# A change to a kernel

A Trainium2 kernel in raw Bass. Each change is traced through the code before it is run; then its result is given, and at the end why.

## The inputs

The reference program's inputs, by name, type and shape:

~~~text
dense_ctx: float32 [2048, 16]
ids: int32 [2048, 39]
tbl_0: float32 [125000, 16]
tbl_1: float32 [125000, 16]
tbl_2: float32 [125000, 16]
tbl_3: float32 [125000, 16]
tbl_4: float32 [1250, 16]
tbl_5: float32 [125000, 16]
tbl_6: float32 [1250, 16]
tbl_7: float32 [1000, 16]
tbl_8: float32 [1000, 16]
tbl_9: float32 [12500, 16]
tbl_10: float32 [125000, 16]
tbl_11: float32 [12500, 16]
tbl_12: float32 [1000, 16]
tbl_13: float32 [1250, 16]
tbl_14: float32 [1000, 16]
tbl_15: float32 [125000, 16]
tbl_16: float32 [1000, 16]
tbl_17: float32 [1250, 16]
tbl_18: float32 [12500, 16]
tbl_19: float32 [1250, 16]
tbl_20: float32 [1250, 16]
tbl_21: float32 [125000, 16]
tbl_22: float32 [12500, 16]
tbl_23: float32 [1000, 16]
tbl_24: float32 [125000, 16]
tbl_25: float32 [125000, 16]
tbl_26: float32 [12500, 16]
tbl_27: float32 [1250, 16]
tbl_28: float32 [1250, 16]
tbl_29: float32 [1000, 16]
tbl_30: float32 [125000, 16]
tbl_31: float32 [1000, 16]
tbl_32: float32 [1250, 16]
tbl_33: float32 [125000, 16]
tbl_34: float32 [1000, 16]
tbl_35: float32 [1000, 16]
tbl_36: float32 [1250, 16]
tbl_37: float32 [125000, 16]
tbl_38: float32 [1250, 16]
W_top1: float32 [272, 512]
b_top1: float32 [512]
W_top2: float32 [512, 256]
b_top2: float32 [256]
W_top3: float32 [256, 1]
L0_rec_W0: float32 [1521, 128]
L0_rec_W1: float32 [2496, 128]
L0_rec_W2: float32 [2496, 128]
L0_rec_b0: float32 [128]
L0_rec_b1: float32 [128]
L0_rec_b2: float32 [128]
~~~

## The kernel

This version passes the check below.

~~~python
from contextlib import ExitStack
from functools import partial
import numpy as np
import concourse.bass as bass
from concourse import mybir
F32 = mybir.dt.float32
F32R = mybir.dt.float32r
I32 = mybir.dt.int32
ALU = mybir.AluOpType
ACT = mybir.ActivationFunctionType
AX = mybir.AxisListType
P = 128
BATCH = 2048
FIELDS = 39
DIM = 16
TILES = BATCH // P
DB = 4
BPT = DIM // DB
BLOCKS = TILES * BPT
COLS = DB * P
LAYER = 128
HIDDEN = LAYER // 2
DELTAS = 3
OFFSETS = FIELDS // 2 + 1
K0 = -(-OFFSETS // DELTAS)
ROWS0 = FIELDS * DELTAS
FQ = 4
GB = 32
KF = -(-FIELDS // FQ)
NG = HIDDEN // GB
XROWS = FIELDS + K0 * DELTAS - 1
PAIR = 2
SG = KF // PAIR
KINDS = ("N" * -(-K0 // PAIR), "PNDPDPPNPN", "PNDPDPPNPN")
SLOTS = tuple(len(k) for k in KINDS)
WHOLE_W = [(layer, i) for layer in (1, 2) for i in range(SLOTS[layer]) if KINDS[layer][i] == "N"]
SPLIT_W = [(layer, i) for layer in (1, 2) for i in range(SLOTS[layer]) if KINDS[layer][i] != "N"]
N_RING = 8
RAW_RING = 2
P_RING = 4
D_RING = 4
GATHERS = (11, 10, 10, 8)
SCR = 4
XC = 2
READ0_AFTER, READ1_AFTER = (7,9,9), (7,9,9)
READ_X_AFTER = 7
DENSE = 16
H1, H2 = 512, 256
M1, M2 = H1 // P, H2 // P
CHUNKS = BATCH // COLS
assert SLOTS[1] == SLOTS[2] == NG * SG and KF % PAIR == 0 and BPT == 4 and SCR == BPT
assert sum(GATHERS) == FIELDS
def slots_before(kinds, layer, m, i=0):
    s0, s1, s2 = (sum(k in kinds for k in KINDS[n]) for n in range(3))
    within = sum(k in kinds for k in KINDS[layer][:i])
    peeled = isinstance(m, int)
    step = s0 + s1 + s2
    first = 2 * s0 + s1
    last = first + step * (BLOCKS - 2)
    if layer == 0:
        return (m * s0 if peeled and m < 2 else m * step + (first - 2 * step)) + within
    if layer == 1:
        if peeled and m in (0, BLOCKS - 1):
            return (2 * s0 if m == 0 else last) + within
        return m * step + (first - step + s0 + within)
    if peeled and m >= BLOCKS - 2:
        return last + s1 + (m - (BLOCKS - 2)) * s2 + within
    return m * step + (first + s0 + s1 + within)
for _kinds, _ring, _size in (("N", N_RING, 1), ("P", RAW_RING, 1), ("P", P_RING, 1), ("D", D_RING, PAIR)):
    assert BPT * _size * sum(k in _kinds for ks in KINDS for k in ks) % _ring == 0
def vector_order(layer):
    tiles = [(i, k) for i in range(SLOTS[layer]) if KINDS[layer][i] == "D" for k in range(PAIR)]
    order, open_tile = [], None
    for i in range(SLOTS[layer]):
        if KINDS[layer][i] == "D":
            continue
        order.append(("slot", i))
        if open_tile:
            order.append(("rest", *open_tile))
            open_tile = None
        if tiles and tiles[0][0] <= i + 1:
            open_tile = tiles.pop(0)
            order.append(("mult", *open_tile))
    if open_tile:
        order.append(("rest", *open_tile))
    assert not tiles and order[-1] == ("slot", SLOTS[layer] - 1)
    return order
def group_index(layer, m):
    peeled = isinstance(m, int)
    if layer == 0:
        return m if peeled and m < 2 else m * 3 - 3
    if layer == 1:
        if peeled and m == 0:
            return 2
        return 3 * m if peeled and m == BLOCKS - 1 else m * 3 + 1
    if peeled and m >= BLOCKS - 2:
        return 3 * (BLOCKS - 1) + 1 + (m - (BLOCKS - 2))
    return m * 3 + 5
def build(nc, ids, tables, dense_t, w0a, w0b, w_whole, w_split, b_cin, wt1, bt1, wt2, bt2, wt3, y):
    with ExitStack() as ctx:
        def sb(name, shape, dt=F32):
            return ctx.enter_context(nc.sbuf_tensor(name, shape, dt))
        def ps(name, shape):
            return ctx.enter_context(nc.psum_tensor(name, shape, F32))
        def sem(name):
            return ctx.enter_context(nc.semaphore(name))
        x_scratch = nc.dram_tensor("x_scratch", (SCR, XROWS, COLS), F32)
        z_scratch = nc.dram_tensor("z_scratch", (2, P, BATCH), F32)
        ids_tile = sb("ids_tile", [P, FIELDS], I32)
        emb = sb("emb", [P, FIELDS * DIM])
        emb_rep = sb("emb_rep", [P, DIM, ROWS0])
        ident = sb("ident", [P, P])
        x_t = sb("x_t", [ROWS0, COLS])
        x_shift = sb("x_shift", [P, K0, COLS])
        x_copy = sb("x_copy", [P, XC, KF, COLS])
        prod = sb("prod", [P, N_RING + RAW_RING, PAIR, COLS])
        p_hi = sb("p_hi", [P, P_RING, PAIR, COLS], F32R)
        p_lo = sb("p_lo", [P, P_RING, PAIR, COLS], F32R)
        d_hi = sb("d_hi", [P, D_RING, COLS], F32R)
        d_lo = sb("d_lo", [P, D_RING, COLS], F32R)
        w0_sb = sb("w0_sb", [ROWS0, K0, LAYER])
        w_sb = sb("w_sb", [P, len(WHOLE_W), PAIR, LAYER])
        w_hi = sb("w_hi", [P, len(SPLIT_W), PAIR, LAYER], F32R)
        w_lo = sb("w_lo", [P, len(SPLIT_W), PAIR, LAYER], F32R)
        w_staged = x_copy[:, 1, :, :].rearrange("p k c -> p (k c)")[:, 0:len(SPLIT_W) * PAIR * LAYER]
        b_sb = sb("b_sb", [P, 3])
        direct01 = sb("direct01", [P, 2, COLS])
        direct2 = sb("direct2", [P, COLS])
        part01 = sb("part01", [P, BPT, P])
        part2 = sb("part2", [P, BPT, P])
        z01 = sb("z01", [P, P])
        z2 = sb("z2", [P, P])
        bt1_sb = sb("bt1_sb", [P, M1])
        bt2_sb = sb("bt2_sb", [P, M2])
        wt3_sb = sb("wt3_sb", [P, M2])
        z_all = x_copy[:, 0, 0:2 * CHUNKS, :].rearrange("p (k c) n -> p k c n", k=2)
        h1 = x_copy[:, 1, 0:2 * M1, :].rearrange("p (a m) n -> p a m n", a=2)
        h2 = prod[:, 0:2, :, :]
        y_sb = prod[0:1, 2:4, :, :].rearrange("p a b n -> p (a b) n")
        shift_flat = x_shift[:, :, :].rearrange("p k n -> p (k n)")
        wt1_z = shift_flat[:, 0:2 * H1].rearrange("p (k n) -> p k n", k=2)
        wt1_d = shift_flat[0:DENSE, 2 * H1:3 * H1]
        dense_sb = shift_flat[0:DENSE, 3 * H1:3 * H1 + BATCH]
        wt2_sb = emb_rep[:, :, :].rearrange("p d f -> p (d f)")[:, 0:M1 * H2].rearrange("p (k n) -> p k n", k=M1)
        x_rep = ps("x_rep", [ROWS0, COLS])
        hid = [ps(f"hid{layer}", [P, NG, COLS]) for layer in (1, 2)]
        acc = ps("acc", [P, 2, COLS])
        stage = ps("stage", [P, COLS])
        ids_loaded = sem("ids_loaded")
        w_loaded = sem("w_loaded")
        mlp_w_loaded = sem("mlp_w_loaded")
        w0_summed = sem("w0_summed")
        w_rounded = sem("w_rounded")
        w_parted = sem("w_parted")
        ident_zeroed = sem("ident_zeroed")
        ident_ready = sem("ident_ready")
        gathers_begun = sem("gathers_begun")
        gathered = sem("gathered")
        emb_copied = sem("emb_copied")
        transposed = sem("transposed")
        x_t_ready = sem("x_t_ready")
        scratch_written = sem("scratch_written")
        shift_loaded = sem("shift_loaded")
        copy_loaded = [sem(f"copy_loaded{i}") for i in range(SG)]
        prod_ready = sem("prod_ready")
        whole_used = sem("whole_used")
        hi_ready = sem("hi_ready")
        lo_ready = sem("lo_ready")
        split_used = sem("split_used")
        tile_staged = sem("tile_staged")
        tile_hi = sem("tile_hi")
        tile_lo = sem("tile_lo")
        tile_used = sem("tile_used")
        group_read = sem("group_read")
        hidden_ready = [sem(f"hidden_ready{layer}") for layer in (1, 2)]
        reduced = sem("reduced")
        parts01 = sem("parts01")
        parts2 = sem("parts2")
        z01_ready = sem("z01_ready")
        z2_ready = sem("z2_ready")
        z_written = sem("z_written")
        z_loaded = sem("z_loaded")
        last_z_loaded = sem("last_z_loaded")
        mlp1_done = sem("mlp1_done")
        mlp2_done = sem("mlp2_done")
        mlp3_done = sem("mlp3_done")
        h1_ready = sem("h1_ready")
        h2_ready = sem("h2_ready")
        y_ready = sem("y_ready")
        y_written = sem("y_written")
        block = ctx.enter_context(nc.Block())
        def prod_at(layer, r, i):
            if KINDS[layer][i] == "N":
                return slots_before("N", layer, r, i) % N_RING
            return N_RING + slots_before("P", layer, r, i) % RAW_RING
        def wait_multiplied(eng, layer, m, slot):
            if KINDS[layer][slot] == "D":
                eng.wait_ge(tile_staged, slots_before("D", layer, m, slot + 1) * PAIR)
            else:
                eng.wait_ge(prod_ready, slots_before("NP", layer, m, slot + 1))
        def wait_contracted(eng, layer, m, slot):
            kind = KINDS[layer][slot]
            before = slots_before(kind, layer, m, slot + 1)
            if kind == "D":
                eng.wait_ge(tile_used, before * PAIR)
            else:
                eng.wait_ge(split_used if kind == "P" else whole_used, before)
        def steps(eng, body):
            for r in range(BPT):
                body(r, r)
            with eng.Fori(1, TILES - 1) as t:
                for j in range(BPT):
                    body(t * BPT + j, 2 * BPT + j)
            for r in range(BLOCKS - BPT, BLOCKS):
                body(r, r)
        @block.sync
        def _(sp):
            def load_ids(t):
                if isinstance(t, int):
                    first = t * FIELDS
                else:
                    first = sp.snap(t * FIELDS)
                if not (isinstance(t, int) and t == 0):
                    sp.wait_ge(gathered, t * (16 * FIELDS))
                sp.dma_start(ids_tile[:, :], ids[:, bass.ds(first, FIELDS)]).then_inc(ids_loaded, 16)
            load_ids(0)
            sp.dma_start(w0_sb[:, :, :], w0a).then_inc(w_loaded, 16)
            sp.dma_start(prod[0:ROWS0, 0:2, :, :].rearrange("p a b c -> p (a b c)")[:, 0:K0 * LAYER],
                         w0b).then_inc(w_loaded, 16)
            sp.dma_start(b_sb[:, :], b_cin).then_inc(w_loaded, 16)
            sp.dma_start(w_staged, w_split).then_inc(w_loaded, 16)
            sp.dma_start(w_sb[:, :, :, :].rearrange("p a b c -> p (a b c)"), w_whole).then_inc(w_loaded, 16)
            sp.dma_start(bt1_sb[:, :], bt1).then_inc(mlp_w_loaded, 16)
            sp.dma_start(bt2_sb[:, :], bt2).then_inc(mlp_w_loaded, 16)
            sp.dma_start(wt3_sb[:, :], wt3).then_inc(mlp_w_loaded, 16)
            def load_shift(m, r):
                slot = r % SCR
                sp.wait_ge(x_t_ready, m + 1)
                sp.dma_start(x_scratch.ap()[slot, 0:FIELDS, :],
                             x_t[0:ROWS0:DELTAS, :]).then_inc(scratch_written, 16)
                sp.dma_start(x_scratch.ap()[slot, FIELDS:XROWS, :],
                             x_t[0:(XROWS - FIELDS) * DELTAS:DELTAS, :]).then_inc(scratch_written, 16)
                sp.wait_ge(scratch_written, m * 32 + 32)
                if r >= 1:
                    wait_multiplied(sp, 0, m - 1, SLOTS[0] - 1)
                for k in range(K0):
                    src = bass.AP(tensor=x_scratch, offset=(slot * XROWS + k * DELTAS) * COLS,
                                  ap=[[COLS, FIELDS], [COLS, DELTAS], [1, COLS]])
                    sp.dma_start(x_shift[0:ROWS0, k, :], src).then_inc(shift_loaded, 16)
            def load_copies(m, r):
                if r == 1:
                    sp.wait_ge(w_parted, 1)
                for i in range(SG):
                    if r >= XC:
                        wait_multiplied(sp, 2, m - XC, SLOTS[2] - SG + i)
                    for q in range(FQ):
                        src = bass.AP(tensor=x_scratch, offset=((r % SCR) * XROWS + i * PAIR * FQ + q) * COLS,
                                      ap=[[0, GB], [FQ * COLS, PAIR], [1, COLS]])
                        sp.dma_start(x_copy[q * GB:(q + 1) * GB, r % XC, i * PAIR:(i + 1) * PAIR, :],
                                     src).then_inc(copy_loaded[i], 16)
            def write_z(t):
                first = t * P if isinstance(t, int) else sp.snap(t * P)
                sp.wait_ge(z01_ready, t + 1)
                sp.wait_ge(z2_ready, t + 1)
                for k, z in enumerate((z01, z2)):
                    sp.dma_start(z_scratch.ap()[k, :, bass.ds(first, P)], z[:, :]).then_inc(z_written, 16)
            load_ids(1)
            load_shift(0, 0)
            load_shift(1, 1)
            load_copies(0, 0)
            def step(n, r, t):
                if r % BPT == 2 and r < BLOCKS - 2 * BPT:
                    load_ids(t + 2)
                if r < BLOCKS - 2:
                    load_shift(n + 2, r + 2)
                if r < BLOCKS - 1:
                    load_copies(n + 1, r + 1)
                if r >= BPT and r % BPT == 2:
                    write_z(t - 1)
            for r in range(BPT):
                step(r, r, 0)
            with sp.Fori(1, TILES - 2) as t:
                for j in range(BPT):
                    step(t * BPT + j, 2 * BPT + j, t)
            for r in range(BLOCKS - 2 * BPT, BLOCKS):
                step(r, r, r // BPT)
            wait_multiplied(sp, 0, BLOCKS - 1, SLOTS[0] - 1)
            sp.wait_ge(transposed, BLOCKS)
            sp.dma_start(wt1_z, wt1[0:2 * P, :].rearrange("(k p) n -> p k n", p=P)).then_inc(mlp_w_loaded, 16)
            sp.dma_start(wt1_d, wt1[2 * P:2 * P + DENSE, :]).then_inc(mlp_w_loaded, 16)
            sp.dma_start(wt2_sb, wt2.rearrange("(k p) n -> p k n", p=P)).then_inc(mlp_w_loaded, 16)
            sp.dma_start(dense_sb, dense_t).then_inc(mlp_w_loaded, 16)
            for i in range(SLOTS[2]):
                wait_multiplied(sp, 2, BLOCKS - 2, i)
            sp.wait_ge(z_written, 32 * (TILES - 1))
            done = (CHUNKS - 1) * COLS
            for k in range(2):
                sp.dma_start(z_all[:, k, 0:CHUNKS - 1, :], z_scratch.ap()[k, :, 0:done]).then_inc(z_loaded, 16)
            write_z(TILES - 1)
            sp.wait_ge(z_written, 32 * TILES)
            for k in range(2):
                sp.dma_start(z_all[:, k, CHUNKS - 1, :], z_scratch.ap()[k, :, done:BATCH]).then_inc(last_z_loaded, 16)
            sp.wait_ge(scratch_written, 32 * BLOCKS)
        @block.gpsimd
        def _(pool):
            nc.gpsimd.memset(ident[:, :], 0.0).then_inc(ident_zeroed, 1)
            def begin_gathers(t):
                pool.wait_ge(ids_loaded, (t + 1) * 16)
                if not (isinstance(t, int) and t == 0):
                    pool.wait_ge(emb_copied, t)
                pool.sem_inc(gathers_begun, 1)
            def gather(f):
                nc.gpsimd.indirect_dma_start(
                    out=emb[:, f * DIM:(f + 1) * DIM], out_offset=None, in_=tables[f],
                    in_offset=bass.IndirectOffsetOnAxis(ap=ids_tile[:, f:f + 1], axis=0),
                ).then_inc(gathered, 16)
            def part_slot(layer, m, r, i):
                pos = prod_at(layer, r, i)
                at = slots_before("P", layer, r, i) % P_RING
                pool.wait_ge(hi_ready, slots_before("P", layer, m, i + 1))
                nc.gpsimd.tensor_tensor(p_lo[:, at, :, :], prod[:, pos, :, :],
                                        p_hi[:, at, :, :].bitcast(F32), ALU.subtract).then_inc(lo_ready, 1)
            p_slots = [[i for i in range(SLOTS[layer]) if KINDS[layer][i] == "P"] for layer in range(3)]
            def step(n, r, t):
                if r < 2:
                    todo = [f for f in range(FIELDS) if f % 2 == r]
                elif r < BLOCKS - BPT - 2:
                    f = sum(GATHERS[:(r - 2) % BPT])
                    todo = list(range(f, f + GATHERS[(r - 2) % BPT]))
                else:
                    todo = []
                work = [(1, n, r, i) for i in p_slots[1]]
                if r >= 1:
                    work += [(2, n - 1, r - 1, i) for i in p_slots[2]]
                for i, w in enumerate(work):
                    part_slot(*w)
                    if i == 1 and todo and r % BPT == 2:
                        begin_gathers(t + 2)
                    if i >= 2 and todo:
                        gather(todo.pop(0))
                for f in todo:
                    gather(f)
            begin_gathers(0)
            for f in range(FIELDS):
                gather(f)
            pool.wait_ge(ident_zeroed, 1)
            nc.gpsimd.affine_select(out=ident[:, :], in_=ident[:, :], compare_op=ALU.not_equal, fill=1.0,
                                    base=0, pattern=[[-1, P]], channel_multiplier=1).then_inc(ident_ready, 1)
            begin_gathers(1)
            for r in range(BPT):
                step(r, r, 0)
            with pool.Fori(1, TILES - 2) as t:
                for j in range(BPT):
                    step(t * BPT + j, 2 * BPT + j, t)
            for r in range(BLOCKS - 2 * BPT, BLOCKS):
                step(r, r, r // BPT)
            for i in p_slots[2]:
                part_slot(2, BLOCKS - 1, BLOCKS - 1, i)
        @block.scalar
        def _(act):
            def copy_emb(t):
                act.wait_ge(gathered, (t + 1) * (16 * FIELDS))
                if not (isinstance(t, int) and t == 0):
                    act.wait_ge(transposed, t * BPT)
                src = emb[:, :].rearrange("p (f d) -> p d f", d=DIM).unsqueeze(3).to_broadcast([P, DIM, FIELDS, DELTAS])
                dst = emb_rep[:, :, :].rearrange("p d (f j) -> p d f j", j=DELTAS)
                nc.scalar.activation(dst, src, ACT.Copy).then_inc(emb_copied, 1)
            def read_x(m, r):
                act.wait_ge(transposed, m + 1)
                if r >= 1:
                    act.wait_ge(scratch_written, m * 32)
                nc.scalar.activation(x_t[:, :], x_rep[:, :], ACT.Copy).then_inc(x_t_ready, 1)
            def read_hidden(layer, m, r, g):
                wait_contracted(act, layer, m, SLOTS[layer] - 1)
                if r >= 1:
                    for i in range(g * SG, (g + 1) * SG):
                        if i == (g + 1) * SG - 1 or KINDS[layer + 1][i + 1:(g + 1) * SG].count("D") == 0 and KINDS[layer + 1][i] == "D":
                            wait_multiplied(act, layer + 1, m - 1, i)
                for q in range(FQ):
                    last = nc.scalar.activation(
                        hid[layer][q * GB:(q + 1) * GB, g, :],
                        acc[g * GB:(g + 1) * GB, group_index(layer, r) % 2, :], ACT.Relu,
                        bias=b_sb[g * GB:(g + 1) * GB, layer:layer + 1])
                last.then_inc(hidden_ready[layer], 1)
            def read_direct(layer, m, r):
                wait_contracted(act, layer, m, SLOTS[layer] - 1)
                bank = acc[:, group_index(layer, r) % 2, :]
                if layer < 2:
                    if layer == 0 and r >= 2:
                        act.wait_ge(reduced, m - 1)
                    nc.scalar.activation(direct01[layer * HIDDEN:(layer + 1) * HIDDEN, r % 2, :],
                                         bank[HIDDEN:LAYER, :], ACT.Relu,
                                         bias=b_sb[HIDDEN:LAYER, layer:layer + 1]).then_inc(group_read, 1)
                else:
                    if r >= 1:
                        act.wait_ge(parts2, m)
                    nc.scalar.activation(direct2[:, :], bank, ACT.Relu,
                                         bias=b_sb[:, layer:layer + 1]).then_inc(group_read, 1)
            def round_slot(layer, m, r, i):
                pos = prod_at(layer, r, i)
                index = slots_before("P", layer, r, i)
                act.wait_ge(prod_ready, slots_before("NP", layer, m, i + 1))
                if index >= P_RING:
                    act.wait_ge(split_used, slots_before("P", layer, m, i) + (1 - P_RING))
                nc.scalar.activation(p_hi[:, index % P_RING, :, :], prod[:, pos, :, :], ACT.Copy).then_inc(hi_ready, 1)
            def round_tile(layer, m, r, i, k):
                index = slots_before("D", layer, r, i) * PAIR + k
                act.wait_ge(tile_staged, slots_before("D", layer, m, i) * PAIR + (k + 1))
                if index >= D_RING:
                    act.wait_ge(tile_used, slots_before("D", layer, m, i) * PAIR + (k + 1 - D_RING))
                nc.scalar.activation(d_hi[:, index % D_RING, :], stage[:, :], ACT.Copy).then_inc(tile_hi, 1)
            def round_layer(layer, m, r, between):
                for what, i, *k in vector_order(layer):
                    if what == "slot" and KINDS[layer][i] == "P":
                        round_slot(layer, m, r, i)
                    if what == "mult":
                        round_tile(layer, m, r, i, *k)
                    for after, read in between:
                        if what == "slot" and i == after:
                            read()
            act.wait_ge(w_loaded, 16 * 5)
            nc.scalar.activation(w_hi[:, :, :, :].rearrange("p a b c -> p (a b c)"), w_staged,
                                 ACT.Copy).then_inc(w_rounded, 1)
            copy_emb(0)
            read_x(0, 0)
            read_x(1, 1)
            read_hidden(0, 0, 0, 0)
            read_hidden(0, 0, 0, 1)
            read_direct(0, 0, 0)
            def step(n, r, t):
                def read_last_layer():
                    if r >= 2:
                        read_direct(2, n - 2, r - 2)
                def read_first_layer(part):
                    if r < BLOCKS - 1:
                        if part < NG:
                            read_hidden(0, n + 1, r + 1, part)
                        else:
                            read_direct(0, n + 1, r + 1)
                def read_next_x():
                    if r < BLOCKS - 2:
                        read_x(n + 2, r + 2)
                def read_middle_layer(part):
                    if part < NG:
                        read_hidden(1, n, r, part)
                    else:
                        read_direct(1, n, r)
                if r % BPT == 2 and r < BLOCKS - BPT:
                    copy_emb(t + 1)
                round_layer(1, n, r, [(1, read_last_layer), (READ_X_AFTER, read_next_x)]
                            + [(i, partial(read_first_layer, part)) for part, i in enumerate(READ0_AFTER)])
                middle = [(i, partial(read_middle_layer, part)) for part, i in enumerate(READ1_AFTER)]
                if r >= 1:
                    round_layer(2, n - 1, r - 1, middle)
                else:
                    for _, read in middle:
                        read()
            for r in range(BPT):
                step(r, r, 0)
            with act.Fori(1, TILES - 1) as t:
                for j in range(BPT):
                    step(t * BPT + j, 2 * BPT + j, t)
            for r in range(BLOCKS - BPT, BLOCKS):
                step(r, r, TILES - 1)
            round_layer(2, BLOCKS - 1, BLOCKS - 1,
                        [(1, lambda: read_direct(2, BLOCKS - 2, BLOCKS - 2))])
            read_direct(2, BLOCKS - 1, BLOCKS - 1)
            act.wait_ge(mlp_w_loaded, 16 * 7)
            def read_h1(c):
                for i in range(0, M1, 2):
                    act.wait_ge(mlp1_done, M1 * c + i + 1)
                    if c >= 2:
                        act.wait_ge(mlp2_done, M2 * (c - 1))
                    nc.scalar.activation(h1[:, c % 2, i, :], hid[i // NG][:, i % NG, :], ACT.Relu,
                                         bias=bt1_sb[:, i:i + 1]).then_inc(h1_ready, 1)
            def read_h2(c):
                act.wait_ge(mlp2_done, M2 * c + 1)
                if c >= 2:
                    act.wait_ge(mlp3_done, c - 1)
                nc.scalar.activation(h2[:, c % 2, 0, :], acc[:, 0, :], ACT.Relu,
                                     bias=bt2_sb[:, 0:1]).then_inc(h2_ready, 1)
            def write_y(c):
                act.wait_ge(mlp3_done, c + 1)
                nc.scalar.activation(y_sb[:, c, :], stage[0:1, :], ACT.Copy).then_inc(y_ready, 1)
                act.wait_ge(y_ready, c + 1)
                act.dma_start(y[:, c * COLS:(c + 1) * COLS], y_sb[:, c, :]).then_inc(y_written, 16)
            read_h1(0)
            for c in range(CHUNKS):
                if c + 1 < CHUNKS:
                    read_h1(c + 1)
                read_h2(c)
                if c >= 1:
                    write_y(c - 1)
            write_y(CHUNKS - 1)
            act.wait_ge(y_written, 16 * CHUNKS)
        @block.vector
        def _(dve):
            dve.wait_ge(w_loaded, 16 * 5)
            nc.vector.tensor_tensor(
                w0_sb[:, :, :], w0_sb[:, :, :],
                prod[0:ROWS0, 0:2, :, :].rearrange("p a b c -> p (a b c)")[:, 0:K0 * LAYER]
                .rearrange("p (k s) -> p k s", k=K0), ALU.add).then_inc(w0_summed, 1)
            dve.wait_ge(w_rounded, 1)
            nc.vector.tensor_tensor(
                w_lo[:, :, :, :].rearrange("p a b c -> p (a b c)"), w_staged,
                w_hi[:, :, :, :].rearrange("p a b c -> p (a b c)").bitcast(F32),
                ALU.subtract).then_inc(w_parted, 1)
            dve.wait_ge(w0_summed, 1)
            def free_slot(layer, m, r, i):
                kind = KINDS[layer][i]
                ring = N_RING if kind == "N" else RAW_RING
                if slots_before(kind, layer, r, i) >= ring:
                    dve.wait_ge(whole_used if kind == "N" else lo_ready,
                                slots_before(kind, layer, m, i) + (1 - ring))
                return prod_at(layer, r, i)
            def products0(m, r):
                dve.wait_ge(shift_loaded, (m + 1) * (16 * K0))
                dve.wait_ge(transposed, m + 1)
                for i in range(SLOTS[0]):
                    k, n = i * PAIR, min(PAIR, K0 - i * PAIR)
                    slot = free_slot(0, m, r, i)
                    nc.vector.tensor_tensor(
                        prod[0:ROWS0, slot, 0:n, :],
                        x_rep[:, :].unsqueeze(1).to_broadcast([ROWS0, n, COLS]),
                        x_shift[0:ROWS0, k:k + n, :], ALU.mult).then_inc(prod_ready, 1)
            def products(layer, m, r):
                for n, (what, i, *tile) in enumerate(vector_order(layer)):
                    g, pair = divmod(i, SG)
                    index = slots_before("D", layer, r, i) * PAIR + sum(tile)
                    count = slots_before("D", layer, m, i) * PAIR + sum(tile)
                    if what != "rest":
                        if g == 0 and not sum(tile):
                            dve.wait_ge(copy_loaded[pair], (m + 1) * (16 * FQ))
                        if n == 0 or i == SG:
                            dve.wait_ge(hidden_ready[layer - 1], m * NG + (g + 1))
                    left = hid[layer - 1][:, g, :]
                    if what == "slot":
                        slot = free_slot(layer, m, r, i)
                        nc.vector.tensor_tensor(
                            prod[:, slot, :, :], left.unsqueeze(1).to_broadcast([P, PAIR, COLS]),
                            x_copy[:, r % XC, pair * PAIR:(pair + 1) * PAIR, :], ALU.mult).then_inc(prod_ready, 1)
                    if what == "mult":
                        if index >= 1:
                            dve.wait_ge(tile_lo, count)
                        nc.vector.tensor_tensor(stage[:, :], left, x_copy[:, r % XC, pair * PAIR + tile[0], :],
                                                ALU.mult).then_inc(tile_staged, 1)
                    if what == "rest":
                        dve.wait_ge(tile_hi, count + 1)
                        nc.vector.tensor_tensor(d_lo[:, index % D_RING, :], stage[:, :],
                                                d_hi[:, index % D_RING, :].bitcast(F32),
                                                ALU.subtract).then_inc(tile_lo, 1)
            def sum_block(direct, part, slot):
                return nc.vector.tensor_reduce(
                    part[:, slot, :], direct.rearrange("p (d b) -> p b d", d=DB), AX.X, ALU.add)
            def sum_tile(part, z):
                return nc.vector.tensor_reduce(z[:, :], part[:, :, :].rearrange("p j b -> p b j"), AX.X, ALU.add)
            def sum01(m, r, t):
                dve.wait_ge(group_read, group_index(1, m) + 1)
                if r >= BPT and r % BPT == 0:
                    dve.wait_ge(z01_ready, t)
                sum_block(direct01[:, r % 2, :], part01, r % BPT).then_inc(reduced, 1)
                if r % BPT == BPT - 1:
                    dve.wait_ge(reduced, m + 1)
                    if r >= BPT:
                        dve.wait_ge(z_written, t * 32)
                    sum_tile(part01, z01).then_inc(z01_ready, 1)
            def sum2(m, r, t):
                dve.wait_ge(group_read, group_index(2, m) + 1)
                if r >= BPT and r % BPT == 0:
                    dve.wait_ge(z2_ready, t)
                sum_block(direct2[:, :], part2, r % BPT).then_inc(parts2, 1)
                if r % BPT == BPT - 1:
                    dve.wait_ge(parts2, m + 1)
                    if r >= BPT:
                        dve.wait_ge(z_written, t * 32)
                    sum_tile(part2, z2).then_inc(z2_ready, 1)
            products0(0, 0)
            def step(n, r, t):
                if r < BLOCKS - 1:
                    products0(n + 1, r + 1)
                if r >= 1:
                    sum01(n - 1, r - 1, t if r % BPT >= 1 else t - 1)
                products(1, n, r)
                if r >= 2:
                    sum2(n - 2, r - 2, t if r % BPT >= 2 else t - 1)
                if r >= 1:
                    products(2, n - 1, r - 1)
            for r in range(BPT):
                step(r, r, 0)
            with dve.Fori(1, TILES - 1) as t:
                for j in range(BPT):
                    step(t * BPT + j, 2 * BPT + j, t)
            for r in range(BLOCKS - BPT, BLOCKS):
                step(r, r, TILES - 1)
            products(2, BLOCKS - 1, BLOCKS - 1)
            sum2(BLOCKS - 2, BLOCKS - 2, TILES - 1)
            sum01(BLOCKS - 1, BLOCKS - 1, TILES - 1)
            sum2(BLOCKS - 1, BLOCKS - 1, TILES - 1)
            dve.wait_ge(mlp_w_loaded, 16 * 7)
            def bias_relu(out, bank, bias):
                return nc.vector.tensor_scalar(out, bank, bias, 0.0, ALU.add, ALU.max)
            def read_h1(c):
                for i in range(1, M1, 2):
                    dve.wait_ge(mlp1_done, M1 * c + i + 1)
                    if c >= 2:
                        dve.wait_ge(mlp2_done, M2 * (c - 1))
                    bias_relu(h1[:, c % 2, i, :], hid[i // NG][:, i % NG, :],
                              bt1_sb[:, i:i + 1]).then_inc(h1_ready, 1)
            read_h1(0)
            for c in range(CHUNKS):
                if c + 1 < CHUNKS:
                    read_h1(c + 1)
                dve.wait_ge(mlp2_done, M2 * (c + 1))
                if c >= 2:
                    dve.wait_ge(mlp3_done, c - 1)
                bias_relu(h2[:, c % 2, 1, :], acc[:, 1, :], bt2_sb[:, 1:2]).then_inc(h2_ready, 1)
        @block.tensor
        def _(pe):
            def transpose_block(m, r, t):
                pe.wait_ge(emb_copied, t + 1)
                if r >= 1:
                    wait_multiplied(pe, 0, m - 1, SLOTS[0] - 1)
                    pe.wait_ge(x_t_ready, m)
                for d in range(DB):
                    last = nc.tensor.transpose(x_rep[:, d * P:(d + 1) * P], emb_rep[:, (r % BPT) * DB + d, :],
                                               ident[:, :])
                last.then_inc(transposed, 1)
            def contract(layer, m, r):
                bank = acc[:, group_index(layer, r) % 2, :]
                if group_index(layer, r) >= 2:
                    pe.wait_ge(group_read, group_index(layer, m) - 1)
                def product(w, rhs, first=False, last=False):
                    return nc.tensor.matmul(bank, w, rhs, start=first, stop=last)
                order = [item for item in vector_order(layer) if item[0] != "mult"]
                for n, (_, i, *tile) in enumerate(order):
                    kind = KINDS[layer][i]
                    start, stop = n == 0, n == len(order) - 1
                    if kind == "N":
                        pe.wait_ge(prod_ready, slots_before("NP", layer, m, i + 1))
                        slot = prod_at(layer, r, i)
                        tiles = min(PAIR, K0 - i * PAIR) if layer == 0 else PAIR
                        for k in range(tiles):
                            if layer == 0:
                                w, rhs = w0_sb[:, i * PAIR + k, :], prod[0:ROWS0, slot, k, :]
                            else:
                                w, rhs = w_sb[:, WHOLE_W.index((layer, i)), k, :], prod[:, slot, k, :]
                            last = product(w, rhs, start and k == 0, stop and k == tiles - 1)
                        last.then_inc(whole_used, 1)
                    if kind == "P":
                        e = SPLIT_W.index((layer, i))
                        at = slots_before("P", layer, r, i) % P_RING
                        pe.wait_ge(hi_ready, slots_before("P", layer, m, i + 1))
                        for k in range(PAIR):
                            product(w_hi[:, e, k, :], p_hi[:, at, k, :], start and k == 0)
                            product(w_lo[:, e, k, :], p_hi[:, at, k, :])
                        pe.wait_ge(lo_ready, slots_before("P", layer, m, i + 1))
                        for k in range(PAIR):
                            last = product(w_hi[:, e, k, :], p_lo[:, at, k, :], False, stop and k == PAIR - 1)
                        last.then_inc(split_used, 1)
                    if kind == "D":
                        e, k = SPLIT_W.index((layer, i)), tile[0]
                        at = (slots_before("D", layer, r, i) * PAIR + k) % D_RING
                        pe.wait_ge(tile_lo, slots_before("D", layer, m, i) * PAIR + (k + 1))
                        product(w_hi[:, e, k, :], d_hi[:, at, :], start)
                        product(w_lo[:, e, k, :], d_hi[:, at, :])
                        product(w_hi[:, e, k, :], d_lo[:, at, :], False, stop).then_inc(tile_used, 1)
            def mlp1(c):
                pe.wait_ge(z_loaded if c < CHUNKS - 1 else last_z_loaded, 32)
                for i in range(M1):
                    bank, cols = hid[i // NG][:, i % NG, :], slice(i * P, (i + 1) * P)
                    if c >= 1:
                        pe.wait_ge(h1_ready, M1 * c)
                    nc.tensor.matmul(bank, wt1_z[:, 0, cols], z_all[:, 0, c, :], start=True, stop=False)
                    nc.tensor.matmul(bank, wt1_z[:, 1, cols], z_all[:, 1, c, :], start=False, stop=False)
                    nc.tensor.matmul(bank, wt1_d[:, cols], dense_sb[:, c * COLS:(c + 1) * COLS],
                                     start=False, stop=True).then_inc(mlp1_done, 1)
            def mlp2(c):
                pe.wait_ge(h1_ready, M1 * (c + 1))
                if c >= 1:
                    pe.wait_ge(h2_ready, M2 * c)
                for i in range(M2):
                    for k in range(M1):
                        last = nc.tensor.matmul(acc[:, i, :], wt2_sb[:, k, i * P:(i + 1) * P], h1[:, c % 2, k, :],
                                                start=(k == 0), stop=(k == M1 - 1))
                    last.then_inc(mlp2_done, 1)
            def mlp3(c):
                pe.wait_ge(h2_ready, M2 * (c + 1))
                if c >= 1:
                    pe.wait_ge(y_ready, c)
                for k in range(M2):
                    last = nc.tensor.matmul(stage[0:1, :], wt3_sb[:, k:k + 1], h2[:, c % 2, k, :],
                                            start=(k == 0), stop=(k == M2 - 1))
                last.then_inc(mlp3_done, 1)
            pe.wait_ge(ident_ready, 1)
            transpose_block(0, 0, 0)
            transpose_block(1, 1, 0)
            pe.wait_ge(w0_summed, 1)
            contract(0, 0, 0)
            pe.wait_ge(w_parted, 1)
            def step(n, r, t):
                if r < BLOCKS - 1:
                    contract(0, n + 1, r + 1)
                if r < BLOCKS - 2:
                    transpose_block(n + 2, r + 2, t if r % BPT < 2 else t + 1)
                contract(1, n, r)
                if r >= 1:
                    contract(2, n - 1, r - 1)
            for r in range(BPT):
                step(r, r, 0)
            with pe.Fori(1, TILES - 1) as t:
                for j in range(BPT):
                    step(t * BPT + j, 2 * BPT + j, t)
            for r in range(BLOCKS - BPT, BLOCKS):
                step(r, r, TILES - 1)
            contract(2, BLOCKS - 1, BLOCKS - 1)
            pe.wait_ge(mlp_w_loaded, 16 * 7)
            pe.wait_ge(group_read, 3 * BLOCKS)
            mlp1(0)
            for c in range(CHUNKS):
                if c + 1 < CHUNKS:
                    mlp1(c + 1)
                mlp2(c)
                if c >= 1:
                    mlp3(c - 1)
            mlp3(CHUNKS - 1)
def kernel(**inputs):
    import concourse.bacc as bacc
    from concourse.bass_utils import run_bass_kernel_spmd
    nc = bacc.Bacc("TRN2", target_bir_lowering=False, num_devices=1)
    arrays = {}
    def given(name, a):
        a = np.ascontiguousarray(a)
        arrays[name] = a
        return nc.dram_tensor(name, a.shape, mybir.dt.from_np(a.dtype), kind="ExternalInput").ap()
    def arr(name):
        return np.asarray(inputs[name])
    ids = given("ids_in", arr("ids").reshape(TILES, P, FIELDS).transpose(1, 0, 2).reshape(P, TILES * FIELDS))
    tables = [given(f"tbl_{f}_in", arr(f"tbl_{f}")) for f in range(FIELDS)]
    dense_t = given("dense_t_in", arr("dense_ctx").T)
    w = arr("L0_rec_W0").reshape(FIELDS, FIELDS, LAYER)
    pairs = [np.zeros((FIELDS, DELTAS, K0, LAYER), w.dtype) for _ in range(2)]
    fields = np.arange(FIELDS)
    for k in range(K0):
        for j in range(DELTAS):
            delta = k * DELTAS + j
            if delta < OFFSETS:
                pairs[0][:, j, k] = w[fields, (fields + delta) % FIELDS]
                if delta > 0:
                    pairs[1][:, j, k] = w[(fields + delta) % FIELDS, fields]
    w0a = given("w0a_in", pairs[0].reshape(ROWS0, K0, LAYER))
    w0b = given("w0b_in", pairs[1].reshape(ROWS0, K0 * LAYER))
    def by_tile(w):
        full = np.zeros((KF * FQ, HIDDEN, LAYER), w.dtype)
        full[:FIELDS] = w.reshape(FIELDS, HIDDEN, LAYER)
        return full.reshape(KF, FQ, NG, GB, LAYER).transpose(1, 3, 2, 0, 4).reshape(P, NG * SG, PAIR * LAYER)
    w12 = np.stack([by_tile(arr("L0_rec_W1")), by_tile(arr("L0_rec_W2"))], axis=1)
    w_whole, w_split = (given(name, np.stack([w12[:, layer - 1, i] for layer, i in which], axis=1).reshape(P, -1))
                        for name, which in (("w_whole_in", WHOLE_W), ("w_split_in", SPLIT_W)))
    b_cin = given("b_cin_in", np.stack([arr(f"L0_rec_b{i}") for i in range(3)], axis=1))
    wt1 = given("wt1_in", arr("W_top1"))
    bt1 = given("bt1_in", arr("b_top1").reshape(M1, P).T)
    wt2 = given("wt2_in", arr("W_top2"))
    bt2 = given("bt2_in", arr("b_top2").reshape(M2, P).T)
    wt3 = given("wt3_in", arr("W_top3").reshape(M2, P).T)
    y = nc.dram_tensor("y_out", (1, BATCH), F32, kind="ExternalOutput").ap()
    build(nc, ids, tables, dense_t, w0a, w0b, w_whole, w_split, b_cin, wt1, bt1, wt2, bt2, wt3, y)
    result = run_bass_kernel_spmd(nc, [arrays], core_ids=[0])
    return result.results[0]["y_out"].reshape(BATCH, 1)
~~~

## The check

Each version is built for the chip and then run in the instruction-level simulator with its race detector on. The run must end, and the outputs must be finite and agree with the reference within bounds. A version can fail by a data race, a semaphore race, a deadlock, NaN or inf, wrong values, a read of memory that it has not written, or a refusal by the build. The simulator fills memory that was never written with NaN and refuses most reads of bytes that still belong to an earlier tile. The race detector takes semaphore waits and drains, with what follows from them, as order. Queue order serves between TensorE's matmuls and transposes, except in the row-tile case below; on another engine it does not order a compute instruction's write after an earlier compute instruction's read, whatever the distance. It also counts as data races, when nothing orders them, two engines on one PSUM bank and 32-partition quadrant, reads included; two matmuls from different row tiles of one tiling mode into one bank and quadrant; and two Pool instructions in which different Q7 cores both read or both write the same 16 partitions, the cores being counted from each operand's start partition. A wait on an engine's compute instruction covers its earlier compute instructions. Most reads of SBUF or PSUM bytes last written under another tensor's name are refused, padding included.

## Change 1, to the kernel above

~~~diff
--- before.py
+++ after.py
@@ -31,11 +31,11 @@
 XROWS = FIELDS + K0 * DELTAS - 1
 PAIR = 2
 SG = KF // PAIR
-KINDS = ("N" * -(-K0 // PAIR), "PNDPDPPNPN", "PNDPDPPNPN")
+KINDS = ("F" * -(-K0 // PAIR), "PNDPDPPNPN", "PNDPDPPNPN")
 SLOTS = tuple(len(k) for k in KINDS)
 WHOLE_W = [(layer, i) for layer in (1, 2) for i in range(SLOTS[layer]) if KINDS[layer][i] == "N"]
 SPLIT_W = [(layer, i) for layer in (1, 2) for i in range(SLOTS[layer]) if KINDS[layer][i] != "N"]
-N_RING = 8
+N_RING = 4
 RAW_RING = 2
 P_RING = 4
 D_RING = 4
@@ -43,7 +43,9 @@
 SCR = 4
 XC = 2
 READ0_AFTER, READ1_AFTER = (7,9,9), (7,9,9)
-READ_X_AFTER = 7
+READ_X_AFTER = 4
+SUM01_AFTER = 5
+FIRST_AFTER = (4, 6, 8, 9)
 DENSE = 16
 H1, H2 = 512, 256
 M1, M2 = H1 // P, H2 // P
@@ -51,23 +53,19 @@
 assert SLOTS[1] == SLOTS[2] == NG * SG and KF % PAIR == 0 and BPT == 4 and SCR == BPT
 assert sum(GATHERS) == FIELDS
 def slots_before(kinds, layer, m, i=0):
-    s0, s1, s2 = (sum(k in kinds for k in KINDS[n]) for n in range(3))
+    s1, s2 = (sum(k in kinds for k in KINDS[n]) for n in (1, 2))
     within = sum(k in kinds for k in KINDS[layer][:i])
     peeled = isinstance(m, int)
-    step = s0 + s1 + s2
-    first = 2 * s0 + s1
-    last = first + step * (BLOCKS - 2)
-    if layer == 0:
-        return (m * s0 if peeled and m < 2 else m * step + (first - 2 * step)) + within
+    last = s1 + (s1 + s2) * (BLOCKS - 2)
     if layer == 1:
         if peeled and m in (0, BLOCKS - 1):
-            return (2 * s0 if m == 0 else last) + within
-        return m * step + (first - step + s0 + within)
+            return (0 if m == 0 else last) + within
+        return m * (s1 + s2) + (within - s2)
     if peeled and m >= BLOCKS - 2:
         return last + s1 + (m - (BLOCKS - 2)) * s2 + within
-    return m * step + (first + s0 + s1 + within)
+    return m * (s1 + s2) + (2 * s1 + within)
 for _kinds, _ring, _size in (("N", N_RING, 1), ("P", RAW_RING, 1), ("P", P_RING, 1), ("D", D_RING, PAIR)):
-    assert BPT * _size * sum(k in _kinds for ks in KINDS for k in ks) % _ring == 0
+    assert BPT * _size * sum(k in _kinds for ks in KINDS[1:] for k in ks) % _ring == 0
 def vector_order(layer):
     tiles = [(i, k) for i in range(SLOTS[layer]) if KINDS[layer][i] == "D" for k in range(PAIR)]
     order, open_tile = [], None
@@ -113,7 +111,7 @@
         x_t = sb("x_t", [ROWS0, COLS])
         x_shift = sb("x_shift", [P, K0, COLS])
         x_copy = sb("x_copy", [P, XC, KF, COLS])
-        prod = sb("prod", [P, N_RING + RAW_RING, PAIR, COLS])
+        prod = sb("prod", [P, SLOTS[0] + N_RING + RAW_RING, PAIR, COLS])
         p_hi = sb("p_hi", [P, P_RING, PAIR, COLS], F32R)
         p_lo = sb("p_lo", [P, P_RING, PAIR, COLS], F32R)
         d_hi = sb("d_hi", [P, D_RING, COLS], F32R)
@@ -162,6 +160,8 @@
         scratch_written = sem("scratch_written")
         shift_loaded = sem("shift_loaded")
         copy_loaded = [sem(f"copy_loaded{i}") for i in range(SG)]
+        first_ready = sem("first_ready")
+        first_used = sem("first_used")
         prod_ready = sem("prod_ready")
         whole_used = sem("whole_used")
         hi_ready = sem("hi_ready")
@@ -190,16 +190,23 @@
         y_written = sem("y_written")
         block = ctx.enter_context(nc.Block())
         def prod_at(layer, r, i):
+            if layer == 0:
+                return i
             if KINDS[layer][i] == "N":
-                return slots_before("N", layer, r, i) % N_RING
-            return N_RING + slots_before("P", layer, r, i) % RAW_RING
+                return SLOTS[0] + slots_before("N", layer, r, i) % N_RING
+            return SLOTS[0] + N_RING + slots_before("P", layer, r, i) % RAW_RING
         def wait_multiplied(eng, layer, m, slot):
-            if KINDS[layer][slot] == "D":
+            if layer == 0:
+                eng.wait_ge(first_ready, m * SLOTS[0] + (slot + 1))
+            elif KINDS[layer][slot] == "D":
                 eng.wait_ge(tile_staged, slots_before("D", layer, m, slot + 1) * PAIR)
             else:
                 eng.wait_ge(prod_ready, slots_before("NP", layer, m, slot + 1))
         def wait_contracted(eng, layer, m, slot):
             kind = KINDS[layer][slot]
+            if kind == "F":
+                eng.wait_ge(first_used, m * SLOTS[0] + (slot + 1))
+                return
             before = slots_before(kind, layer, m, slot + 1)
             if kind == "D":
                 eng.wait_ge(tile_used, before * PAIR)
@@ -513,17 +520,18 @@
                     dve.wait_ge(whole_used if kind == "N" else lo_ready,
                                 slots_before(kind, layer, m, i) + (1 - ring))
                 return prod_at(layer, r, i)
-            def products0(m, r):
-                dve.wait_ge(shift_loaded, (m + 1) * (16 * K0))
-                dve.wait_ge(transposed, m + 1)
-                for i in range(SLOTS[0]):
-                    k, n = i * PAIR, min(PAIR, K0 - i * PAIR)
-                    slot = free_slot(0, m, r, i)
-                    nc.vector.tensor_tensor(
-                        prod[0:ROWS0, slot, 0:n, :],
-                        x_rep[:, :].unsqueeze(1).to_broadcast([ROWS0, n, COLS]),
-                        x_shift[0:ROWS0, k:k + n, :], ALU.mult).then_inc(prod_ready, 1)
-            def products(layer, m, r):
+            def products0(m, r, i):
+                if i == 0:
+                    dve.wait_ge(shift_loaded, (m + 1) * (16 * K0))
+                    dve.wait_ge(transposed, m + 1)
+                if r >= 1:
+                    dve.wait_ge(first_used, m * SLOTS[0] + (i + 1 - SLOTS[0]))
+                k, n = i * PAIR, min(PAIR, K0 - i * PAIR)
+                nc.vector.tensor_tensor(
+                    prod[0:ROWS0, i, 0:n, :],
+                    x_rep[:, :].unsqueeze(1).to_broadcast([ROWS0, n, COLS]),
+                    x_shift[0:ROWS0, k:k + n, :], ALU.mult).then_inc(first_ready, 1)
+            def products(layer, m, r, between):
                 for n, (what, i, *tile) in enumerate(vector_order(layer)):
                     g, pair = divmod(i, SG)
                     index = slots_before("D", layer, r, i) * PAIR + sum(tile)
@@ -549,6 +557,9 @@
                         nc.vector.tensor_tensor(d_lo[:, index % D_RING, :], stage[:, :],
                                                 d_hi[:, index % D_RING, :].bitcast(F32),
                                                 ALU.subtract).then_inc(tile_lo, 1)
+                    for after, work in between:
+                        if what == "slot" and i == after:
+                            work()
             def sum_block(direct, part, slot):
                 return nc.vector.tensor_reduce(
                     part[:, slot, :], direct.rearrange("p (d b) -> p b d", d=DB), AX.X, ALU.add)
@@ -574,17 +585,24 @@
                     if r >= BPT:
                         dve.wait_ge(z_written, t * 32)
                     sum_tile(part2, z2).then_inc(z2_ready, 1)
-            products0(0, 0)
+            for m in range(2):
+                for i in range(SLOTS[0]):
+                    products0(m, m, i)
             def step(n, r, t):
-                if r < BLOCKS - 1:
-                    products0(n + 1, r + 1)
-                if r >= 1:
-                    sum01(n - 1, r - 1, t if r % BPT >= 1 else t - 1)
-                products(1, n, r)
+                sums = []
+                if r >= 1:
+                    sums = [(SUM01_AFTER, partial(sum01, n - 1, r - 1, t if r % BPT >= 1 else t - 1))]
+                products(1, n, r, sums)
                 if r >= 2:
                     sum2(n - 2, r - 2, t if r % BPT >= 2 else t - 1)
-                if r >= 1:
-                    products(2, n - 1, r - 1)
+                firsts = []
+                if r < BLOCKS - 2:
+                    firsts = [(after, partial(products0, n + 2, r + 2, i)) for i, after in enumerate(FIRST_AFTER)]
+                if r >= 1:
+                    products(2, n - 1, r - 1, firsts)
+                else:
+                    for _, first in firsts:
+                        first()
             for r in range(BPT):
                 step(r, r, 0)
             with dve.Fori(1, TILES - 1) as t:
@@ -592,7 +610,7 @@
                     step(t * BPT + j, 2 * BPT + j, t)
             for r in range(BLOCKS - BPT, BLOCKS):
                 step(r, r, TILES - 1)
-            products(2, BLOCKS - 1, BLOCKS - 1)
+            products(2, BLOCKS - 1, BLOCKS - 1, [])
             sum2(BLOCKS - 2, BLOCKS - 2, TILES - 1)
             sum01(BLOCKS - 1, BLOCKS - 1, TILES - 1)
             sum2(BLOCKS - 1, BLOCKS - 1, TILES - 1)
@@ -635,8 +653,8 @@
                 for n, (_, i, *tile) in enumerate(order):
                     kind = KINDS[layer][i]
                     start, stop = n == 0, n == len(order) - 1
-                    if kind == "N":
-                        pe.wait_ge(prod_ready, slots_before("NP", layer, m, i + 1))
+                    if kind in "FN":
+                        wait_multiplied(pe, layer, m, i)
                         slot = prod_at(layer, r, i)
                         tiles = min(PAIR, K0 - i * PAIR) if layer == 0 else PAIR
                         for k in range(tiles):
@@ -645,7 +663,7 @@
                             else:
                                 w, rhs = w_sb[:, WHOLE_W.index((layer, i)), k, :], prod[:, slot, k, :]
                             last = product(w, rhs, start and k == 0, stop and k == tiles - 1)
-                        last.then_inc(whole_used, 1)
+                        last.then_inc(whole_used if kind == "N" else first_used, 1)
                     if kind == "P":
                         e = SPLIT_W.index((layer, i))
                         at = slots_before("P", layer, r, i) % P_RING
@@ -698,10 +716,10 @@
             contract(0, 0, 0)
             pe.wait_ge(w_parted, 1)
             def step(n, r, t):
+                if r < BLOCKS - 2:
+                    transpose_block(n + 2, r + 2, t if r % BPT < 2 else t + 1)
                 if r < BLOCKS - 1:
                     contract(0, n + 1, r + 1)
-                if r < BLOCKS - 2:
-                    transpose_block(n + 2, r + 2, t if r % BPT < 2 else t + 1)
                 contract(1, n, r)
                 if r >= 1:
                     contract(2, n - 1, r - 1)
~~~

### Trace

1. Hunks in order.
- Constants: `KINDS[0]` becomes `"FFFF"` (K0 = 7, so four slots), `N_RING` goes 8 to 4, `READ_X_AFTER` goes 7 to 4, and `SUM01_AFTER = 5` and `FIRST_AFTER = (4, 6, 8, 9)` are new.
- `slots_before` drops layer 0; the ring assert drops `KINDS[0]`.
- `prod` becomes `SLOTS[0] + N_RING + RAW_RING` slots.
- Semaphores `first_ready` and `first_used` are new.
- `prod_at`, `wait_multiplied` and `wait_contracted` get layer 0 branches.
- `products0` becomes one slot per call; `products` takes `between`.
- The DVE prologue and `step` are reordered; the tail passes `[]`.
- `contract` handles `"F"`; the PE `step` moves `transpose_block` ahead of `contract(0, ...)`.

2. `prod` space: it was 8 + 2 = 10 slots and is now 4 + 4 + 2 = 10 slots. There is no growth. Slots 0..3 hold layer 0, 4..7 the N ring, 8..9 the raw ring.

3. Does `slots_before` follow the new order L1(0), L1(1), L2(0), L1(2), L2(1)? With s slots per layer, L1(0) = 0, L1(1) = 2s - s = s, L2(0) = 2s, L1(2) = 3s, L2(1) = 4s. At the end L1(15·4+3 = 63) = s + 2s·62 = 125s, and the general form gives 126s - s = 125s. L2(62) = 126s and L2(63) = 127s. The counts agree. Ring assert: N is 6·4 = 24, divisible by 4; P is 10·4 = 40, divisible by 2 and 4; D is 4·4·2 = 32, divisible by 4. It closes.

4. Is `w0b`, staged in `prod` slots 0 and 1, overwritten by layer 0 before the sum reads it? DVE executes `dve.wait_ge(w0_summed, 1)` before any `products0`, so the sum has completed. That closes it.

5. Prologue. DVE runs `products0(0, 0, i)` without a ring wait, then `products0(1, 1, i)` with `first_used >= 4 + (i + 1 - 4) = i + 1`. PE issues `transpose_block(0)`, `transpose_block(1)` (needs `first_ready >= 4` and `x_t_ready >= 1`), then `contract(0, 0, 0)`, which raises `first_used` to 4. No cycle arises here: the first transpose needs only embeddings, ACT's `read_x(0, 0)` and `read_x(1, 1)` raise `x_t_ready` to 2, and SP's `load_shift(0, 0)` and `load_shift(1, 1)` need 1 and 2. `shift_loaded` reaches 2·112 = 224, which `products0(1, ...)` awaits. The prologue completes with `first_ready` = 8.

6. PSUM bank of `x_rep`: can ACT's `read_x` and DVE's `products0` read it together? `products0(m)` waits `shift_loaded >= (m + 1) * 112`, and those loads follow `sp.wait_ge(x_t_ready, m + 1)`. The reads are ordered. The next transpose waits on both readers, through `first_ready` and `x_t_ready`. It closes.

7. Which entries does `vector_order(1)` contain? `"PNDPDPPNPN"` has P at 0, 3, 5, 6, 8, N at 1, 7, 9, and D at 2 and 4. By hand:
- i = 0: slot 0; the first tile (2, 0) needs 2 <= 1, no.
- i = 1: slot 1, mult (2, 0).
- i = 2: D, `continue`.
- i = 3: slot 3, rest (2, 0), mult (2, 1).
- i = 4: D, `continue`.
- i = 5: slot 5, rest (2, 1), mult (4, 0).
- i = 6: slot 6, rest (4, 0), mult (4, 1).
- i = 7: slot 7, rest (4, 1).
- i = 8, 9: slots.

The order holds slots 0, 1, 3, 5, 6, 7, 8, 9. There is no `("slot", 4)`.

8. Does anything rely on slot 4? `round_layer` calls a hook only under `if what == "slot" and i == after`. Its list holds `(READ_X_AFTER, read_next_x)`, now (4, `read_next_x`). Index 4 occurs only as `mult` and `rest`, which fail the first half of the condition. Thus `read_next_x` is never called, for any r. At the old value 7, slot 7 is an N and the hook fired. The calls left for `read_x` are the two in the prologue.

9. The same test on DVE: `FIRST_AFTER[0] = 4`, and `KINDS[2]` is the same string, so inside `products(2, ...)` the hook for `products0(n + 2, r + 2, 0)` never fires either. That hook carries the `shift_loaded` and `transposed` waits under `if i == 0`, and one of four increments of `first_ready`. For r = 0 the `else` branch calls all four directly, so block 2 would still be complete; block 3 would lack its slot 0. `SUM01_AFTER = 5` names a P slot and does fire.

10. Following step 8 to its end. `x_t_ready` is incremented only in `read_x`, so it stops at 2.
- SP after `load_copies(0, 0)` enters `step(0, 0, 0)`: `load_ids` is not due, then `load_shift(2, 2)` waits `x_t_ready >= 3`. SP stops for ever, before `load_copies(1, 1)`.
- DVE in step 0 runs `products(1, 0, 0, [])`. It needs `copy_loaded[i] >= 64`, which `load_copies(0, 0)` supplies, and `hidden_ready1`. Then, r being 0, it calls `products0(2, 2, 0)`, which waits `shift_loaded >= 3 * 112 = 336`. Only 224 arrive. DVE stops.
- PE in step 0 passes `transpose_block(2, 2, 0)`: the printed argument is t = 0, `emb_copied >= 1`, `first_ready >= 8`, `x_t_ready >= 2`, all met. It goes on through `contract(0, 1, 1)` and `contract(1, 0, 0)`. In step 1, `transpose_block(3, 3, 0)` waits `first_ready >= 12`, and only 8 exist. PE stops.
- ACT finishes step 0, including `read_hidden(0, 1, 1, ...)` (needs `first_used >= 8`, met), and the middle reads. In step 1 `round_slot(1, 1, 1, 0)` waits for a product that DVE never makes.
- Pool finishes its available gathers and waits on `hi_ready` for block 1.

11. Can anything flag earlier than this stop? Layer 1's N products in block 0 take slots 4, 5, 6, used for the first time, and P products alternate 8 and 9 behind `lo_ready` as before. `contract(0, 1, 1)` uses accumulator bank 1, `contract(1, 0, 0)` bank 0 after `group_read >= 1`. `transpose_block(2, ...)` writes `x_rep` after all four `products0(1)` reads, by `first_ready >= 8`, and after `read_x(1, 1)`, by `x_t_ready >= 2`. `first_ready` has one incrementing engine, as does `first_used`. No race or unwritten read turns up in the part that executes.

12. Weighing. The stop in step 10 is certain on every schedule: a hook keyed to slot 4, a D slot, is never reached. The missing `products0` slot in step 9 is a second fault of the same kind but lies behind the first. The forecast is a hang in the first blocks, with SP on `x_t_ready >= 3`, DVE on `shift_loaded >= 336` and PE on `first_ready >= 12`.

Verdict before the run: it deadlocks (chance of passing: 2 in 100).

### Result

The version deadlocked.

~~~text
DeadlockException: Deadlock detected!
simulate(): machine quiescent with 8 timeline(s) still parked — deadlock:
  The program has branches, so an instruction said to be still to come may never run.
  Core 0: SP is stuck at I-107 (DMACopy, kernel.py:246): x_t_ready (Sem112) is 2 and must be >= 3. Everything found on this core that adds to it has run; ACT I-1730 (Activation, kernel.py:379) is the last in program order.
  Core 0: PL is stuck at I-1009 (TensorTensor, kernel.py:328): hi_ready (Sem124) is 5 and must be >= 6. ACT I-1790 (Activation, kernel.py:412) would add 1, but comes 1 instruction after I-1789, where ACT is stuck; 114 more instructions would add to it.
  Core 0: ACT is stuck at I-1789 (EventSemaphore, just before kernel.py:412): prod_ready (Sem122) is 8 and must be >= 9. DVE I-3340 (TensorTensor, kernel.py:547) would add 1, but comes 6 instructions after I-3329, where DVE is stuck; 183 more instructions would add to it.
  Core 0: PE is stuck at I-4893 (EventSemaphore, just before kernel.py:643): first_ready (Sem120) is 8 and must be >= 12. DVE I-3330 (TensorTensor, kernel.py:530) would add 1, but comes 1 instruction after I-3329, where DVE is stuck; 30 more instructions would add to it.
  Core 0: DVE is stuck at I-3329 (EventSemaphore, just before kernel.py:530): shift_loaded (Sem114) is 224 and must be >= 336. SP I-111 (DMACopy, kernel.py:256) would add 16, but comes 3 instructions after I-107, where SP is stuck; 97 more instructions would add to it.
~~~

## Trying a fix

Steps 8 to 10 hold. No `read_x(2, 2)` leaves `x_t_ready` at 2 for SP's 3, `shift_loaded` at 224 for DVE's 336 and `first_ready` at 8 for PE's 12. Both hook constants must name slots in `vector_order`, step 9's `FIRST_AFTER[0]` included.

~~~diff
--- before.py
+++ after.py
@@ -44,7 +44,7 @@
 XC = 2
 READ0_AFTER, READ1_AFTER = (7,9,9), (7,9,9)
-READ_X_AFTER = 4
+READ_X_AFTER = 6
 SUM01_AFTER = 5
-FIRST_AFTER = (4, 6, 8, 9)
+FIRST_AFTER = (5, 6, 8, 9)
 DENSE = 16
 H1, H2 = 512, 256
~~~

Slots 5 and 6 are P slots, so both hooks fire. Slot 5 would be too early for `read_x`: SP could then issue `load_copies(1, 1)` before DVE's block 0 wait on `copy_loaded[4]`, made at tile (4, 0). Slot 6 follows `round_tile` of that tile, which orders the increments after the wait. PE transposes block n + 2 first in its step, so no wait cycle appears. The risk is a hidden fault in the loop or tail; a pass is likely. Chance of passing: 88 in 100.

The patched version passed the check.

The run confirms that with keys 6 and 5 the hooks fire and the program ends without a reported race; it was not run on a chip. The patch cures the fault. It gives up part of the earlier `read_x`, two slots later than the 4 intended. Dropping `what == "slot"` from the hook condition would not serve instead: index 4 has four entries in `vector_order`, two `mult` and two `rest`, so the hook would be called four times. That slot 5 is too early for `read_x` is reasoned from the code, and neither line was tested alone.

## Why change 1 failed

The deciding rule is in the code: `round_layer` calls a hook under `if what == "slot" and i == after`, and `vector_order` does `continue` on a "D" index before `("slot", i)` is appended. Before the change, `READ_X_AFTER = 7` named an N slot.

A chip would hang too (not run): the increments are absent from the program, and the Trainium skill's page on debugging hangs lists unsatisfiable semaphore waits as a cause.

The trace in hindsight. Steps 7, 8 and 10 decided it, and the stops that step 10 names for SP, DVE, PE, ACT and Pool match the message.

Two side statements are false. Step 4 places `w0b` in `prod` slots 0 and 1; the view spans both, but its `K0 * LAYER` = 896 columns all lie in slot 0, which holds 1024. Step 5 says "the first transpose needs only embeddings"; `pe.wait_ge(ident_ready, 1)` also stands before it. The conclusions of both steps survive.

Step 9's second fault, `FIRST_AFTER[0] = 4`, lies behind the first stop, and no run shows it alone; the patched version has 5 there. The failing run did not settle the later blocks; the patched version ran through them and passed.

To carry over. When a change moves work to a callback keyed by slot index, or alters such a key, list the entries that the loop really emits and check that each key is among them. Then count the increments left on every semaphore which that callback raised.
